# A change to a kernel

A Trainium2 kernel in raw Bass. Each change is traced through the code before it is run; then its result is given, and at the end why.

## The inputs

The reference program's inputs, by name, type and shape:

~~~text
L0_attn_hidden_states: float32 [8, 512, 512]
L0_attn_w_q: float32 [512, 512]
L0_attn_w_kv: float32 [64, 512]
L0_attn_w_proj: float32 [512, 512]
L0_attn_b_proj: float32 [512]
L0_ffn_gate_w: float32 [32, 512]
L0_ffn_gate_bias: float32 [32]
L0_ffn_fc1_w: float32 [256, 512]
L0_ffn_fc2_w: float32 [512, 256]
L0_ffn_w1: float32 [32, 256, 256]
L0_ffn_w2: float32 [32, 256, 256]
L0_ffn_shared_up_w: float32 [1024, 512]
L0_ffn_shared_down_w: float32 [512, 1024]
~~~

## The kernel

This version passes the check below. Parts that the changes do not touch are left out, as marked.

~~~python
import numpy as np
import concourse.bass as bass
from concourse import mybir
from contextlib import ExitStack
F32 = mybir.dt.float32
F32R = mybir.dt.float32r
U32 = mybir.dt.uint32
I32 = mybir.dt.int32
ALU = mybir.AluOpType
ACT = mybir.ActivationFunctionType
AX = mybir.AxisListType
P = 128
B, S, D = 8, 512, 512
T = B * S
TB = S // P
G = T // P
KC = D // P
NH, HD = 16, 32
LAT, INTER, E = 256, 256, 32
NG, GE = 4, 8
TOPG, TOPK = 2, 8
SH = 1024
LC, IC, SC = LAT // P, INTER // P, SH // P
ROUTED_SCALE = 2.5
EPS = 1e-5
FG = LAT + E
FULL_TILES = T * TOPK // P
SLOT_TILES = FULL_TILES + E
SLOTS = SLOT_TILES * P
ROW = LAT + E + 1
SPARE = P
BIG = 3.0e38
BASE = 16
WIDTHS = dict(ident=P, tri=P, mask=S, cosq=S, sinq=S, cosk=S, sink=S, token=G, earlier=NG * NG, tile=3, lane=1, spare=1)
COL, _at = {}, 0
for _n, _w in WIDTHS.items():
    COL[_n] = slice(_at, _at + _w)
    _at += _w
NCONST = _at
def at(i, per, n):
    return i * per + (BASE + n)
def three(pe, out, lhs, rhs, first, last):
    (lh, ll), (rh, rl) = lhs, rhs
# ... lines 44 to 128 stand in the diff
            pool.wait_ge(zero_made, 1)
            for a in sums:
                pool.dma_start(a.rearrange("(g p) l -> p g l", p=P),
                               zero[:, :].unsqueeze(1).broadcast_to([P, G + 1, LAT])).then_inc(zeroed, 16)
# ... lines 133 to 239 stand in the diff
                dve.wait_ge(chain, linked[0])
            def grouped(a):
                return a[:, :, :].rearrange("p g (n e) -> p (g n) e", e=GE)
            def per_group(a):
                return a[:, :, :].rearrange("p g n -> p (g n)")
            nc.vector.memset(ones[:, :], 1.0).then_inc(ones_made, 1)
            dve.wait_ge(exp_made, 1)
            dve.wait_ge(b_in, 16)
            link(nc.vector.tensor_scalar(score[:, :, :], score[:, :, :], 1.0, None, ALU.add))
            link(nc.vector.reciprocal(score[:, :, :], score[:, :, :]))
            link(nc.vector.tensor_tensor(biased[:, :, :], score[:, :, :],
                                         bia[:, :].unsqueeze(1).broadcast_to([P, G, E]), ALU.add))
            link(nc.vector.tensor_reduce(per_group(first_g), grouped(biased), AX.X, ALU.max))
# ... lines 253 to 284 left out
            dve.sem_inc(picked_made, 1)
# ... lines 286 to 291 left out
            dve.wait_ge(counted, 2)
# ... lines 293 to 341 left out
            nc.vector.tensor_copy(expert_i[:, :], expert_f[:, :]).then_inc(expert_made, 1)
NSLOT = NH + 1
HC = NH // KC
SHALF = S // 2
ROWS = [3, 2, 1, 0]
SPC = [0, 128, 384, 768]
NSP = 10 * P
PTC = {0: (0, 0), 1: (512, 128), 3: (896, 384), 2: (1024, 256)}
def q_slot(n):
    return (n - 1) * HC
Q_AT = {q_slot(n): n for n in range(1, KC)}
U_ORDER = []
for _s in range(NH):
    U_ORDER.append(f"up{_s}")
    if _s in Q_AT:
        U_ORDER.append(f"q{Q_AT[_s]}")
U_ORDER += ["q0", "kv", "vt"]
QK_AT = {"q1": 0, "q2": 1, "q3": 2, "q0": 3, "kv": 4}
# ... lines 360 to 395 stand in the diff
            return ctx.enter_context(nc.sbuf_tensor(name, shape, dt))
        def sem(name):
            return ctx.enter_context(nc.semaphore(name))
        def pb(name):
            return ctx.enter_context(nc.psum_tensor(name, [P, S], F32))
        ident = cst[:, COL["ident"]]
        mask = cst[:, COL["mask"]]
        tables = {"q": (cst[:, COL["cosq"]], cst[:, COL["sinq"]]), "k": (cst[:, COL["cosk"]], cst[:, COL["sink"]])}
        (wq_hi, wq_lo), (wkv_hi, wkv_lo), (up_hi, up_lo), (down_hi, down_lo) = [
            [w.rearrange("p (c n) -> p c n", c=c) for w in pair]
            for pair, c in ((wq, KC), (wkv, KC), (wup, KC), (wdown, SC))]
        xh = sb("m_xh", [P, KC, S], F32R)
# ... lines 408 to 417 left out
        low = sb("m_low", [P, 2, TB])
        total = sb("m_total", [P, 2, TB])
        inv = sb("m_inv", [P, 2, TB])
        pt = sb("m_pt", [P, 2, NSP])
# ... lines 422 to 438 left out
        qk_copied, hi_made = sem("m_qk_copied"), sem("m_hi_made")
        exp_done, relu_made, sqhi_made = sem("m_exp_done"), sem("m_relu_made"), sem("m_sqhi_made")
        ta_out, o_out = sem("m_ta_out"), sem("m_o_out")
        rot_step, rotated, lo_made, v_made = sem("m_rot_step"), sem("m_rotated"), sem("m_lo_made"), sem("m_v_made")
# ... lines 443 to 452 left out
        block = ctx.enter_context(nc.Block())
# ... lines 454 to 541 left out
            def high(b, name):
                act.wait_ge(rotated, at(b, NQK, QK_AT[name] + 1))
                if name == "kv":
                    act.wait_ge(s_done, at(b, NH * TB, NH * TB))
                    nc.scalar.activation(ks[:, :], kv[0:96, :], ACT.Copy).then_inc(hi_made, 1)
                else:
                    c = int(name[1:])
                    bb, cc = before(b if c else b + 1, c)
                    act.wait_ge(qs_in[cc % 2], stacked(bb, cc))
                    nc.scalar.activation(qhi[:, :], q[:, :], ACT.Copy).then_inc(hi_made, 1)
# ... lines 552 to 608 left out
        def _(dve):
# ... lines 610 to 656 left out
            with dve.Fori(0, B) as b:
# ... lines 658 to 690 left out
                def add_result(k):
# ... lines 692 to 696 left out
                    for i in range(2):
                        r_ = res[:, 2 * (k % 2) + i, :]
                        last = nc.vector.tensor_tensor(r_, psY[i][:, :], r_, ALU.add)
# ... lines 700 to 731 left out
        def _(pe):
# ... lines 733 to 766 left out
            with pe.Fori(0, B) as b:
# ... lines 768 to 834 left out
                def attention_result(k):
                    pe.wait_ge(y_out, at(b, 4, k + 2))
                    for i in range(2):
                        tok = slice((2 * k + i) * P, (2 * k + i + 1) * P)
                        for c in range(KC):
                            mm = pe.matmul(psY[i][:, :], ot[:, c, tok], wproj[:, c, :], start=(c == 0), stop=(c == KC - 1))
                    mm.then_inc(y_done, 1)
# ... lines 842 to 861 left out
                pe.wait_ge(o_out, at(b, KC, KC))
# ... lines 863 to 867 left out
NR = 8
NY = 4
def experts(nc, w1, w2, cst, experts_dram, xs, sums):
    with ExitStack() as ctx:
        def sb(name, shape, dt=F32):
            return ctx.enter_context(nc.sbuf_tensor(name, shape, dt))
        def sem(name):
            return ctx.enter_context(nc.semaphore(name))
        def pb(name):
            return ctx.enter_context(nc.psum_tensor(name, [P, S], F32))
        ident = cst[:, COL["ident"]]
        W = LC * INTER
        w1_sb = sb("e_w1", [P, E * W])
        w2_sb = sb("e_w2", [P, E * W])
        table = sb("e_table", [1, 3 * P], I32)
        row = [sb(f"e_row{u}", [P, ROW]) for u in range(NR)]
        xt = [sb(f"e_xt{u}", [P, LAT]) for u in range(2)]
        relu = [sb(f"e_relu{u}", [P, INTER]) for u in range(2)]
        ht = [sb(f"e_ht{u}", [P, INTER]) for u in range(2)]
        y = [sb(f"e_y{u}", [P, LAT]) for u in range(NY)]
        psX, psH, psT, psY = ([pb(f"e_ps{n}{u}") for u in range(2)] for n in "XHTY")
        w_in = [sem("e_w1_in"), sem("e_w2_in")]
        table_in = sem("e_table_in")
        passed = sem("e_passed")
        row_in = [sem(f"e_row_in{u}") for u in range(NR)]
        x_turned, h_done, h_turned, y_done = sem("e_x_turned"), sem("e_h_done"), sem("e_h_turned"), sem("e_y_done")
# ... lines 894 to 912 stand in the diff
            return i * (16 * NR // 2) + 16 * (u // 2 + 1)
        def first(i, u, n):
            return isinstance(i, int) and i * NR + u < n
        @block.sync
        def _(sp):
            sp.dma_start(table[:, :], experts_dram.rearrange("(a n) -> a n", a=1)).then_inc(table_in, 16)
            def load(i, u):
                if not first(i, u, NR):
                    sp.wait_ge(added[u % 2], sums_done(i, u - NR))
                sp.dma_start(row[u][:, :], xs[bass.ds(i * NR * P + u * P, P), :]).then_inc(row_in[u], 16)
            for u in range(NR):
                load(0, u)
            for k in range(4):
                cols = slice(k * E * W // 4, (k + 1) * E * W // 4)
                sp.dma_start(w1_sb[:, cols], w1[:, cols]).then_inc(w_in[0], 16)
            with sp.Fori(1, SLOT_TILES // NR) as i:
                for u in range(NR):
                    load(i, u)
        @block.scalar
        def _(act):
            for s_ in (xt_made, ht_made):
                act.sem_inc(s_, BASE)
            for k in range(4):
                cols = slice(k * E * W // 4, (k + 1) * E * W // 4)
                act.dma_start(w2_sb[:, cols], w2[:, cols]).then_inc(w_in[1], 16)
            def turned_x(i, u):
                act.wait_ge(x_turned, num(i, u, 1))
                act.wait_ge(h_done, num(i, u, -1))
                nc.scalar.activation(xt[u % 2][:, :], psX[u % 2][:, 0:LAT], ACT.Copy).then_inc(xt_made, 1)
            def turned_h(i, u):
# ... lines 943 to 949 stand in the diff
                dve.sem_inc(s_, BASE)
            dve.wait_ge(table_in, 16)
            def rectify(i, u):
                dve.wait_ge(h_done, num(i, u, 1))
                dve.wait_ge(h_turned, num(i, u, -1))
                nc.vector.tensor_scalar(relu[u % 2][:, :], psH[u % 2][:, 0:INTER], 0.0, None, ALU.max).then_inc(relu_made, 1)
            def weigh(i, u):
                e = dve.value_load(table[0:1, bass.ds(i * NR + u, 1)], min_val=0, max_val=E - 1)
                dve.wait_ge(y_done, num(i, u, 1))
                if not first(i, u, NY):
# ... lines 960 to 966 stand in the diff
                pool.wait_ge(y_made, num(i, u, 1))
                if not first(i, u, 2):
                    pool.wait_ge(added[u % 2], sums_done(i, u - 2))
                pool.sem_inc(passed, 1)
# ... lines 971 to 977 stand in the diff
        def _(pe):
            for s_ in (x_turned, h_done, h_turned, y_done):
                pe.sem_inc(s_, BASE)
            pe.wait_ge(table_in, 16)
            def turn_x(i, u):
                pe.wait_ge(row_in[u % NR], i * 16 + (16 if u >= 0 else 0))
                pe.wait_ge(xt_made, num(i, u, -1))
                for c in range(LC):
                    mm = pe.transpose(psX[u % 2][:, c * P:(c + 1) * P], row[u % NR][:, c * P:(c + 1) * P], ident)
                mm.then_inc(x_turned, 1)
            expert = {}
            def load_expert(i, u):
                expert[u % NR] = pe.value_load(table[0:1, bass.ds(i * NR + u, 1)], min_val=0, max_val=E - 1)
            def product(i, u, w, out, lhs, out_free, lhs_made, done):
# ... lines 992 to 994 left out
                for c in range(LC):
                    mm = pe.matmul(out[u % 2][:, 0:INTER], lhs[u % 2][:, c * P:(c + 1) * P],
                                   w[:, bass.ds(e * W + c * INTER, INTER)], start=(c == 0), stop=(c == LC - 1))
                mm.then_inc(done, 1)
            def hidden(i, u):
                if first(i, u, 1):
                    pe.wait_ge(w_in[0], 64)
                product(i, u, w1_sb, psH, xt, relu_made, xt_made, h_done)
            def turn_h(i, u):
                pe.wait_ge(relu_made, num(i, u, 1))
                pe.wait_ge(ht_made, num(i, u, -1))
                for c in range(IC):
                    mm = pe.transpose(psT[u % 2][:, c * P:(c + 1) * P], relu[u % 2][:, c * P:(c + 1) * P], ident)
                mm.then_inc(h_turned, 1)
            def result(i, u):
# ... lines 1010 to 1016 stand in the diff
        def sb(name, shape, dt=F32):
            return ctx.enter_context(nc.sbuf_tensor(name, shape, dt))
        def sem(name):
            return ctx.enter_context(nc.semaphore(name))
        ident = cst[:, COL["ident"]]
        w = sb("c_w", [P, LC, D])
        a, z = ([sb(f"c_{n}{u}", [P, LAT]) for u in range(R)] for n in "az")
        y = [sb(f"c_y{u}", [P, LAT]) for u in range(2)]
        yt = [sb(f"c_yt{u}", [P, LAT]) for u in range(2)]
        part = [sb(f"c_part{u}", [P, D]) for u in range(R)]
        psT, psO = ([ctx.enter_context(nc.psum_tensor(f"c_ps{n}{u}", [P, S], F32)) for u in range(2)] for n in "TO")
        w_in = sem("c_w_in")
        sums_in, part_in, saved = ([sem(f"c_{n}{u}") for u in range(R)] for n in ("sums_in", "part_in", "saved"))
        y_made, turned, yt_made, done, added = (sem(f"c_{n}") for n in ("y_made", "turned", "yt_made", "done", "added"))
        block = ctx.enter_context(nc.Block())
        @block.sync
        def _(sp):
            sp.dma_start(w[:, :, :].rearrange("p c n -> p (c n)"), fc2).then_inc(w_in, 16)
            for s_ in saved:
                sp.sem_inc(s_, 16 * BASE)
            with sp.Fori(0, G // R) as i:
                for u in range(R):
                    rows = bass.ds(i * R * P + u * P, P)
                    sp.wait_ge(y_made, at(i, R, u + 1 - R))
                    sp.dma_start(a[u][:, :], sums[0][rows, :]).then_inc(sums_in[u], 16)
                    sp.dma_start(z[u][:, :], sums[1][rows, :]).then_inc(sums_in[u], 16)
                    sp.wait_ge(saved[u], i * 16 + 16 * BASE)
                    sp.dma_start(part[u][:, :], partial[rows, :]).then_inc(part_in[u], 16)
        @block.scalar
        def _(act):
            act.sem_inc(yt_made, BASE)
            with act.Fori(0, G // R) as i:
                for u in range(R):
                    act.wait_ge(turned, at(i, R, u + 1))
                    act.wait_ge(done, at(i, R, u - 1))
                    nc.scalar.activation(yt[u % 2][:, :], psT[u % 2][:, 0:LAT], ACT.Copy).then_inc(yt_made, 1)
                    act.wait_ge(added, at(i, R, u + 1))
                    act.dma_start(out[bass.ds(i * R * P + u * P, P), :], part[u][:, :]).then_inc(saved[u], 16)
            for u in range(R):
                act.wait_ge(saved[u], 16 * (BASE + G // R))
        @block.vector
        def _(dve):
            dve.sem_inc(y_made, BASE)
            dve.sem_inc(added, BASE)
            with dve.Fori(0, G // R) as i:
                for u in range(R):
                    dve.wait_ge(sums_in[u], i * 32 + 32)
                    dve.wait_ge(turned, at(i, R, u - 1))
                    nc.vector.tensor_tensor(y[u % 2][:, :], a[u][:, :], z[u][:, :], ALU.add).then_inc(y_made, 1)
                    dve.wait_ge(done, at(i, R, u + 1))
                    dve.wait_ge(part_in[u], i * 16 + 16)
                    nc.vector.tensor_tensor(part[u][:, :], psO[u % 2][:, :], part[u][:, :], ALU.add).then_inc(added, 1)
        @block.tensor
        def _(pe):
            pe.sem_inc(turned, BASE)
            pe.sem_inc(done, BASE)
            pe.wait_ge(w_in, 16)
            with pe.Fori(0, G // R) as i:
                for u in range(R):
                    pe.wait_ge(y_made, at(i, R, u + 1))
                    pe.wait_ge(yt_made, at(i, R, u - 1))
                    for c in range(LC):
                        mm = pe.transpose(psT[u % 2][:, c * P:(c + 1) * P], y[u % 2][:, c * P:(c + 1) * P], ident)
                    mm.then_inc(turned, 1)
                    pe.wait_ge(yt_made, at(i, R, u + 1))
                    pe.wait_ge(added, at(i, R, u - 1))
                    for c in range(LC):
                        mm = pe.matmul(psO[u % 2][:, :], yt[u % 2][:, c * P:(c + 1) * P], w[:, c, :],
                                       start=(c == 0), stop=(c == LC - 1))
                    mm.then_inc(done, 1)
# ... lines 1087 to 1111 left out
def build(nc, x, w_fc1_gate, gate_bias, wq, wkv, wproj, bproj, wup, wdown, w1, w2, wfc2, consts, out):
    xnt_hi = nc.dram_tensor("xnt_hi", (B + 1, P, KC, S), F32, kind="Internal").ap()
    xnt_lo = nc.dram_tensor("xnt_lo", (B + 1, P, KC, S), F32, kind="Internal").ap()
    xlat = nc.dram_tensor("xlat", (T, LAT), F32, kind="Internal").ap()
    slot_rows = nc.dram_tensor("slot_rows", (SLOTS, ROW), F32, kind="Internal").ap()
    experts_dram = nc.dram_tensor("tile_experts", (3 * P,), I32, kind="Internal").ap()
    sums = [nc.dram_tensor(f"sums{u}", (T + SPARE, LAT), F32, kind="Internal").ap() for u in range(2)]
    partial = nc.dram_tensor("partial", (T, D), F32, kind="Internal").ap()
    with ExitStack() as ctx:
        cst = ctx.enter_context(nc.sbuf_tensor("cst", [P, NCONST], F32))
        with ExitStack() as inner:
            def sb(name, shape, dt=F32):
                return inner.enter_context(nc.sbuf_tensor(name, shape, dt))
            weights_sb = sb("weights", [P, G, E])
            slots_sb = sb("slots", [P, G, TOPK], U32)
            pads_sb = sb("pads", [P, E], U32)
            with nc.semaphore("cst_in") as cst_in, nc.Block() as block:
                @block.sync
# ... lines 1130 to 1146 stand in the diff
        combine(nc, wfc2, cst, sums, partial, out)
def columns(w, chunks):
    return np.ascontiguousarray(w.reshape(chunks, P, -1).transpose(1, 0, 2).reshape(P, -1))
def per_expert(w):
    w = w.transpose(0, 2, 1).reshape(E, LC, P, -1)
    return np.ascontiguousarray(w.transpose(2, 0, 1, 3).reshape(P, -1))
# ... lines 1153 to 1181 left out
~~~

## The check

Each version is built for the chip and then run in the instruction-level simulator with its race detector on. The run must end, and the outputs must be finite and agree with the reference within bounds. A version can fail by a data race, a semaphore race, a deadlock, NaN or inf, wrong values, a read of memory that it has not written, or a refusal by the build. The simulator fills memory that was never written with NaN and refuses most reads of bytes that still belong to an earlier tile. The race detector takes semaphore waits and drains, with what follows from them, as order. Queue order serves between TensorE's matmuls and transposes, except in the row-tile case below; on another engine it does not order a compute instruction's write after an earlier compute instruction's read, whatever the distance. It also counts as data races, when nothing orders them, two engines on one PSUM bank and 32-partition quadrant, reads included; two matmuls from different row tiles of one tiling mode into one bank and quadrant; and two Pool instructions in which different Q7 cores both read or both write the same 16 partitions, the cores being counted from each operand's start partition. A wait on an engine's compute instruction covers its earlier compute instructions. Most reads of SBUF or PSUM bytes last written under another tensor's name are refused, padding included.

## Change 1, to the kernel above

~~~diff
--- before.py
+++ after.py
@@ -44,85 +44,83 @@
     pe.matmul(out, ll, rh, start=first, stop=False)
     pe.matmul(out, lh, rl, start=False, stop=False)
     return pe.matmul(out, lh, rh, start=False, stop=last)
-def front(nc, x, fc1g, bias, xnt_hi, xnt_lo, xlat, cst, weights_sb, slots_sb, pads_sb, experts_dram, sums):
+def pipeline(eng, stages, turns, per):
+    for s in range(per):
+        for lag, step in stages:
+            if s >= lag:
+                step(0, s - lag)
+    with eng.Fori(1, turns) as i:
+        for s in range(per):
+            for lag, step in stages:
+                step(i, s - lag)
+    for s in range(max(lag for lag, _ in stages)):
+        for lag, step in stages:
+            if s < lag:
+                step(turns, s - lag)
+def front(nc, x, fc1g, xnt_hi, xnt_lo, xlat, cst, logits, sums):
     with ExitStack() as ctx:
         def sb(name, shape, dt=F32):
             return ctx.enter_context(nc.sbuf_tensor(name, shape, dt))
         def sem(name):
             return ctx.enter_context(nc.semaphore(name))
+        R = 2
         zero = sb("f_zero", [P, LAT])
         ident = cst[:, COL["ident"]]
         wst = sb("f_wst", [P, KC, FG])
         whi = sb("f_whi", [P, KC, FG], F32R)
         wlo = sb("f_wlo", [P, KC, FG], F32R)
-        bia = sb("f_bias", [P, E])
-        xt = sb("f_xt", [P, TB, D])
+        xt = [sb(f"f_xt{u}", [P, TB, D]) for u in range(R)]
         xn = sb("f_xn", [P, TB, D])
-        hi = sb("f_hi", [P, KC, S], F32R)
-        lo = sb("f_lo", [P, KC, S], F32R)
-        xl = sb("f_xl", [P, TB, FG])
+        hi = [sb(f"f_hi{u}", [P, KC, S], F32R) for u in range(R)]
+        lo = [sb(f"f_lo{u}", [P, KC, S], F32R) for u in range(R)]
+        xl = [sb(f"f_xl{u}", [P, TB, FG]) for u in range(R)]
         stats = sb("f_stats", [P, TB, 6])
         mv = sb("f_mv", [P, TB, 2])
         veps = sb("f_veps", [P, TB])
         half = sb("f_half", [P, TB])
         tmp = sb("f_tmp", [P, TB])
         rstd = sb("f_rstd", [P, TB])
-        logits = sb("f_logits", [P, G, E])
-        score = sb("f_score", [P, G, E])
-        biased = sb("f_biased", [P, G, E])
-        equal = sb("f_equal", [P, G, E])
-        other = sb("f_other", [P, G, E])
-        picked = sb("f_picked", [P, G, E])
-        first_g = sb("f_first", [P, G, NG])
-        second_g = sb("f_second", [P, G, NG])
-        twice_g = sb("f_twice", [P, G, NG])
-        beats = sb("f_beats", [P, G, NG, NG])
-        ties = sb("f_ties", [P, G, NG, NG])
-        top8 = sb("f_top8", [P, G, TOPK])
-        token_sum = sb("f_token_sum", [P, G])
-        ones = sb("f_ones", [P, P])
-        before = [sb(f"f_before{i}", [P, G, E]) for i in range(2)]
-        count = sb("f_count", [P, E])
-        count_i = sb("f_count_i", [P, E], I32)
-        tiles = [sb(f"f_tiles{i}", [P, E]) for i in range(2)]
-        start = sb("f_start", [P, E])
-        end = sb("f_end", [P, E])
-        pad = [sb(f"f_pad{i}", [P, E]) for i in range(2)]
-        owner = sb("f_owner", [P, 3, E])
-        expert_f = sb("f_expert_f", [P, 3])
-        expert_i = sb("f_expert_i", [P, 3], I32)
         pt = [ctx.enter_context(nc.psum_tensor(f"f_pt{c}", [P, S], F32)) for c in range(KC)]
         pf = [ctx.enter_context(nc.psum_tensor(f"f_pf{i}", [P, S], F32)) for i in range(TB)]
         passed = sem("f_passed")
-        w_in, b_in = sem("f_w_in"), sem("f_b_in")
-        x_in = [sem(f"f_x_in{i}") for i in range(TB)]
+        w_in = sem("f_w_in")
+        x_in = [sem(f"f_x_in{u}") for u in range(R)]
         chain = sem("f_dve_chain")
         whi_made, wlo_made = sem("f_whi_made"), sem("f_wlo_made")
         veps_made, half_made = sem("f_veps_made"), sem("f_half_made")
         xn_made, xnt_done = sem("f_xn_made"), sem("f_xnt_done")
         hi_made, lo_made = sem("f_hi_made"), sem("f_lo_made")
         fc_done, xl_made, lg_made = sem("f_fc_done"), sem("f_xl_made"), sem("f_lg_made")
-        xnt_saved, xl_saved = sem("f_xnt_saved"), sem("f_xl_saved")
-        exp_made, picked_made, counted = sem("f_exp_made"), sem("f_picked_made"), sem("f_counted")
-        copied = sem("f_copied")
+        xnt_saved = [sem(f"f_xnt_saved{u}") for u in range(R)]
+        xl_saved = [sem(f"f_xl_saved{u}") for u in range(R)]
         zero_made, zeroed = sem("f_zero_made"), sem("f_zeroed")
-        ones_made, expert_made, expert_saved = sem("f_ones_made"), sem("f_expert_made"), sem("f_expert_saved")
         block = ctx.enter_context(nc.Block())
+        def after(i, u, per, n):
+            return i * (R * per) + (u * per + BASE + n)
+        def stored(i, u):
+            return i * 32 + (32 * (u // R + 1) + (32 if u % R == 0 else 0))
+        def xl_stored(i, u):
+            return i * 16 + 16 * (u // R + 1)
+        def first(i):
+            return isinstance(i, int) and i == 0
         @block.sync
         def _(sp):
             sp.dma_start(wst[:, :, :], fc1g).then_inc(w_in, 16)
-            sp.dma_start(bia[:, :], bias.partition_broadcast(P)).then_inc(b_in, 16)
-            with sp.Fori(0, B) as b:
-                for i in range(TB):
-                    sp.wait_ge(xn_made, at(b, TB, i + 1 - TB))
-                    sp.dma_start(xt[:, i, :], x[bass.ds(b * S + i * P, P), :]).then_inc(x_in[i], 16)
-            sp.wait_ge(xnt_saved, 16 * (BASE + 2 * B))
-            sp.dma_start(xnt_hi[B], xnt_hi[0]).then_inc(copied, 16)
-            sp.dma_start(xnt_lo[B], xnt_lo[0]).then_inc(copied, 16)
-            sp.wait_ge(copied, 32)
-            sp.wait_ge(expert_made, 1)
-            sp.dma_start(experts_dram.rearrange("(p q) -> p q", p=P), expert_i[:, :]).then_inc(expert_saved, 16)
-            sp.wait_ge(expert_saved, 16)
+            def load(i, u):
+                if not first(i):
+                    sp.wait_ge(xn_made, after(i, u - R, TB, TB))
+                sp.dma_start(xt[u][:, :, :], x[bass.ds(i * R * S + u * S, S), :].rearrange("(i p) d -> p i d", p=P)
+                             ).then_inc(x_in[u], 16)
+            def store_halves(i, u):
+                sp.wait_ge(lo_made, after(i, u, KC, KC))
+                for b in [i * R + u] + ([B] if first(i) and u == 0 else []):
+                    for half_of, to in ((hi, xnt_hi), (lo, xnt_lo)):
+                        sp.dma_start(to[bass.ds(b, 1)].rearrange("a p c s -> (a p) c s"),
+                                     half_of[u % R][:, :, :].bitcast(F32)).then_inc(xnt_saved[u % R], 16)
+            pipeline(sp, ((0, load), (2, store_halves)), B // R, R)
+            for u in range(R):
+                sp.wait_ge(xnt_saved[u], stored(B // R - 1, u))
+                sp.wait_ge(xl_saved[u], xl_stored(B // R - 1, u))
         @block.gpsimd
         def _(pool):
             nc.gpsimd.memset(zero[:, :], 0.0).then_inc(zero_made, 1)
@@ -133,107 +131,180 @@
             pool.wait_ge(zeroed, 16 * len(sums))
         @block.scalar
         def _(act):
-            act.sem_inc(hi_made, BASE)
-            act.sem_inc(xnt_saved, 16 * BASE)
-            act.sem_inc(xl_saved, 16 * BASE)
-            act.sem_inc(half_made, BASE)
-            act.sem_inc(xl_made, BASE)
+            for s_ in (hi_made, half_made, xl_made):
+                act.sem_inc(s_, BASE)
             act.wait_ge(w_in, 16)
             nc.scalar.activation(whi[:, :, :], wst[:, :, :], ACT.Copy).then_inc(whi_made, 1)
-            with act.Fori(0, B) as b:
-                act.wait_ge(veps_made, at(b, 1, 1))
+            def root(i, u):
+                act.wait_ge(veps_made, after(i, u, 1, 1))
                 nc.scalar.activation(half[:, :], veps[:, :], ACT.Sqrt, scale=0.25).then_inc(half_made, 1)
-                act.wait_ge(xnt_done, at(b, TB, TB))
-                act.wait_ge(xnt_saved, b * 32 + 16 * BASE)
-                act.wait_ge(fc_done, at(b, TB, 0))
+            def high(i, u):
+                act.wait_ge(xnt_done, after(i, u, TB, TB))
+                if not first(i):
+                    act.wait_ge(xnt_saved[u % R], stored(i, u - R))
+                act.wait_ge(fc_done, after(i, u - R, TB, TB))
                 for c in range(KC):
-                    nc.scalar.activation(hi[:, c, :], pt[c][:, :], ACT.Copy).then_inc(hi_made, 1)
-                act.wait_ge(xl_saved, b * 16 + 16 * BASE)
-                act.wait_ge(lg_made, at(b, TB, 0))
-                for i in range(TB):
-                    act.wait_ge(fc_done, at(b, TB, i + 1))
-                    nc.scalar.activation(xl[:, i, :], pf[i][:, 0:FG], ACT.Copy).then_inc(xl_made, 1)
-                act.wait_ge(lo_made, at(b, KC, KC))
-                act.dma_start(xnt_hi[bass.ds(b, 1)].rearrange("a p c s -> (a p) c s"),
-                              hi[:, :, :].bitcast(F32)).then_inc(xnt_saved, 16)
-                act.dma_start(xnt_lo[bass.ds(b, 1)].rearrange("a p c s -> (a p) c s"),
-                              lo[:, :, :].bitcast(F32)).then_inc(xnt_saved, 16)
-                act.wait_ge(xl_made, at(b, TB, TB))
-                act.dma_start(xlat[bass.ds(b * S, S), :].rearrange("(i p) l -> p i l", p=P),
-                              xl[:, :, 0:LAT]).then_inc(xl_saved, 16)
-            act.wait_ge(lg_made, at(B, TB, 0))
-            nc.scalar.activation(score[:, :, :], logits[:, :, :], ACT.Exp, scale=-1.0).then_inc(exp_made, 1)
-            act.wait_ge(xnt_saved, 16 * (BASE + 2 * B))
-            act.wait_ge(xl_saved, 16 * (BASE + B))
+                    nc.scalar.activation(hi[u % R][:, c, :], pt[c][:, :], ACT.Copy).then_inc(hi_made, 1)
+            def latent(i, u):
+                if not first(i):
+                    act.wait_ge(xl_saved[u % R], xl_stored(i, u - R))
+                act.wait_ge(lg_made, after(i, u - R, TB, TB))
+                for t in range(TB):
+                    act.wait_ge(fc_done, after(i, u, TB, t + 1))
+                    nc.scalar.activation(xl[u % R][:, t, :], pf[t][:, 0:FG], ACT.Copy).then_inc(xl_made, 1)
+                act.wait_ge(xl_made, after(i, u, TB, TB))
+                act.dma_start(xlat[bass.ds(i * R * S + u * S, S), :].rearrange("(i p) l -> p i l", p=P),
+                              xl[u % R][:, :, 0:LAT]).then_inc(xl_saved[u % R], 16)
+            pipeline(act, ((0, root), (1, high), (2, latent)), B // R, R)
         @block.tensor
         def _(pe):
             pe.sem_inc(xnt_done, BASE)
             pe.sem_inc(fc_done, BASE)
-            pe.wait_ge(wlo_made, 1)
-            with pe.Fori(0, B) as b:
-                pe.wait_ge(lo_made, at(b, KC, 0))
-                for i in range(TB):
-                    pe.wait_ge(xn_made, at(b, TB, i + 1))
+            def turn(i, u):
+                pe.wait_ge(lo_made, after(i, u, KC, 0))
+                for t in range(TB):
+                    pe.wait_ge(xn_made, after(i, u, TB, t + 1))
                     for c in range(KC):
-                        mm = pe.transpose(pt[c][:, i * P:(i + 1) * P], xn[:, i, c * P:(c + 1) * P], ident)
+                        mm = pe.transpose(pt[c][:, t * P:(t + 1) * P], xn[:, t, c * P:(c + 1) * P], ident)
                     mm.then_inc(xnt_done, 1)
-                pe.wait_ge(lo_made, at(b, KC, KC))
-                for i in range(TB):
-                    pe.wait_ge(xl_made, at(b, TB, i + 1 - TB))
+            def multiply(i, u):
+                if first(i) and u == 0:
+                    pe.wait_ge(wlo_made, 1)
+                pe.wait_ge(lo_made, after(i, u, KC, KC))
+                for t in range(TB):
+                    pe.wait_ge(xl_made, after(i, u - 1, TB, t + 1))
                     for c in range(KC):
-                        tok = slice(i * P, (i + 1) * P)
-                        mm = three(pe, pf[i][:, 0:FG], (hi[:, c, tok], lo[:, c, tok]), (whi[:, c, :], wlo[:, c, :]),
-                                   c == 0, c == KC - 1)
+                        tok = slice(t * P, (t + 1) * P)
+                        mm = three(pe, pf[t][:, 0:FG], (hi[u % R][:, c, tok], lo[u % R][:, c, tok]),
+                                   (whi[:, c, :], wlo[:, c, :]), c == 0, c == KC - 1)
                     mm.then_inc(fc_done, 1)
+            pipeline(pe, ((1, turn), (2, multiply)), B // R, R)
+        @block.vector
+        def _(dve):
+            for s_ in (veps_made, xn_made, lo_made, lg_made, chain):
+                dve.sem_inc(s_, BASE)
+            NC = 3 * TB
+            def statistics(i, u):
+                dve.wait_ge(x_in[u], i * 16 + 16)
+                for t in range(TB):
+                    nc.vector.bn_stats(stats[:, t, :], xt[u][:, t, :]).then_inc(chain, 1)
+                dve.wait_ge(chain, after(i, u, NC, 4))
+                dve.wait_ge(xn_made, after(i, u, TB, 0))
+                dve.sem_inc(passed, 1)
+                for t in range(TB):
+                    nc.vector.bn_aggr(mv[:, t, :], stats[:, t, :]).then_inc(chain, 1)
+                dve.wait_ge(chain, after(i, u, NC, 8))
+                nc.vector.tensor_scalar(veps[:, :], mv[:, :, 1], EPS, None, ALU.add).then_inc(veps_made, 1)
+            def normalise(i, u):
+                dve.wait_ge(half_made, after(i, u, 1, 1))
+                dve.wait_ge(veps_made, after(i, u, 1, 1))
+                nc.vector.reciprocal(tmp[:, :], half[:, :]).then_inc(chain, 1)
+                dve.wait_ge(chain, after(i, u, NC, 9))
+                nc.vector.tensor_tensor(tmp[:, :], tmp[:, :], veps[:, :], ALU.mult).then_inc(chain, 1)
+                dve.wait_ge(chain, after(i, u, NC, 10))
+                nc.vector.scalar_tensor_tensor(out=tmp[:, :], in0=tmp[:, :], scalar=0.25, in1=half[:, :],
+                                               op0=ALU.mult, op1=ALU.add).then_inc(chain, 1)
+                dve.wait_ge(chain, after(i, u, NC, 11))
+                nc.vector.reciprocal(rstd[:, :], tmp[:, :]).then_inc(chain, 1)
+                dve.wait_ge(chain, after(i, u, NC, 12))
+                for t in range(TB):
+                    dve.wait_ge(xnt_done, after(i, u, TB, t + 1 - TB))
+                    nc.vector.tensor_scalar(xn[:, t, :], xt[u][:, t, :], mv[:, t, 0:1], rstd[:, t:t + 1],
+                                            ALU.subtract, ALU.mult).then_inc(xn_made, 1)
+            def low(i, u):
+                dve.wait_ge(fc_done, after(i, u - R, TB, TB))
+                if not first(i):
+                    dve.wait_ge(xnt_saved[u % R], stored(i, u - R))
+                for c in range(KC):
+                    dve.wait_ge(hi_made, after(i, u, KC, c + 1))
+                    nc.vector.tensor_tensor(lo[u % R][:, c, :], pt[c][:, :], hi[u % R][:, c, :].bitcast(F32),
+                                            ALU.subtract).then_inc(lo_made, 1)
+            def copy_logits(i, u):
+                for t in range(TB):
+                    dve.wait_ge(xl_made, after(i, u, TB, t + 1))
+                    nc.vector.tensor_copy(logits[:, bass.ds(i * R * TB + (u * TB + t), 1), :],
+                                          xl[u % R][:, t:t + 1, LAT:FG]).then_inc(lg_made, 1)
+            dve.wait_ge(whi_made, 1)
+            nc.vector.tensor_tensor(wlo[:, :, :], wst[:, :, :], whi[:, :, :].bitcast(F32), ALU.subtract).then_inc(wlo_made, 1)
+            pipeline(dve, ((0, statistics), (1, low), (0, normalise), (2, copy_logits)), B // R, R)
+def routing(nc, bias, cst, logits, weights_sb, slots_sb, pads_sb, experts_dram, halves, proj_in_sb, wproj):
+    with ExitStack() as ctx:
+        def sb(name, shape, dt=F32):
+            return ctx.enter_context(nc.sbuf_tensor(name, shape, dt))
+        def sem(name):
+            return ctx.enter_context(nc.semaphore(name))
+        R, W = 4, 2048
+        pieces = []
+        for dram, hi, lo in halves:
+            for a in range(0, hi.shape[1], W):
+                z = min(hi.shape[1], a + W)
+                pieces.append((dram[:, a:z], hi[:, a:z], lo[:, a:z], z - a))
+        stage = sb("r_stage", [P, R, W])
+        bia = sb("r_bias", [P, E])
+        score = sb("r_score", [P, G, E])
+        biased = sb("r_biased", [P, G, E])
+        equal = sb("r_equal", [P, G, E])
+        other = sb("r_other", [P, G, E])
+        picked = sb("r_picked", [P, G, E])
+        first_g = sb("r_first", [P, G, NG])
+        second_g = sb("r_second", [P, G, NG])
+        twice_g = sb("r_twice", [P, G, NG])
+        beats = sb("r_beats", [P, G, NG, NG])
+        ties = sb("r_ties", [P, G, NG, NG])
+        top8 = sb("r_top8", [P, G, TOPK])
+        token_sum = sb("r_token_sum", [P, G])
+        ones = sb("r_ones", [P, P])
+        before = [sb(f"r_before{i}", [P, G, E]) for i in range(2)]
+        count = sb("r_count", [P, E])
+        count_i = sb("r_count_i", [P, E], I32)
+        tiles = [sb(f"r_tiles{i}", [P, E]) for i in range(2)]
+        start = sb("r_start", [P, E])
+        end = sb("r_end", [P, E])
+        pad = [sb(f"r_pad{i}", [P, E]) for i in range(2)]
+        owner = sb("r_owner", [P, 3, E])
+        expert_f = sb("r_expert_f", [P, 3])
+        expert_i = sb("r_expert_i", [P, 3], I32)
+        pt = [ctx.enter_context(nc.psum_tensor(f"r_pt{c}", [P, S], F32)) for c in range(4)]
+        landed = [sem(f"r_landed{r}") for r in range(R)]
+        hi_made, lo_made, proj_in = sem("r_hi_made"), sem("r_lo_made"), sem("r_proj_in")
+        chain, b_in, exp_made, picked_made = sem("r_dve_chain"), sem("r_b_in"), sem("r_exp_made"), sem("r_picked_made")
+        counted, ones_made = sem("r_counted"), sem("r_ones_made")
+        expert_made, expert_saved = sem("r_expert_made"), sem("r_expert_saved")
+        block = ctx.enter_context(nc.Block())
+        @block.sync
+        def _(sp):
+            sp.dma_start(bia[:, :], bias.partition_broadcast(P)).then_inc(b_in, 16)
+            for k, (dram, hi, lo, n) in enumerate(pieces):
+                if k >= R:
+                    sp.wait_ge(lo_made, k - R + 1)
+                sp.dma_start(stage[:, k % R, 0:n], dram).then_inc(landed[k % R], 16)
+            sp.dma_start(proj_in_sb, wproj).then_inc(proj_in, 16)
+            sp.wait_ge(expert_made, 1)
+            sp.dma_start(experts_dram.rearrange("(p q) -> p q", p=P), expert_i[:, :]).then_inc(expert_saved, 16)
+            sp.wait_ge(expert_saved, 16)
+            sp.wait_ge(proj_in, 16)
+        @block.gpsimd
+        def _(pool):
+            for k, (dram, hi, lo, n) in enumerate(pieces):
+                pool.wait_ge(hi_made, k + 1)
+                nc.gpsimd.tensor_tensor(lo, stage[:, k % R, 0:n], hi.bitcast(F32), ALU.subtract).then_inc(lo_made, 1)
+        @block.scalar
+        def _(act):
+            nc.scalar.activation(score[:, :, :], logits[:, :, :], ACT.Exp, scale=-1.0).then_inc(exp_made, 1)
+            for k, (dram, hi, lo, n) in enumerate(pieces):
+                act.wait_ge(landed[k % R], 16 * (k // R + 1))
+                nc.scalar.activation(hi, stage[:, k % R, 0:n], ACT.Copy).then_inc(hi_made, 1)
+        @block.tensor
+        def _(pe):
             pe.wait_ge(picked_made, 1)
             pe.wait_ge(ones_made, 1)
-            pe.wait_ge(lo_made, at(B, KC, 0))
             for h in range(2):
                 half_g = slice(h * G // 2, (h + 1) * G // 2)
                 pe.matmul(pt[h][:, :], cst[:, COL["tri"]], picked[:, half_g, :], start=True, stop=True)
                 pe.matmul(pt[2 + h][:, :], ones[:, :], picked[:, half_g, :], start=True, stop=True).then_inc(counted, 1)
         @block.vector
         def _(dve):
-            dve.sem_inc(veps_made, BASE)
-            dve.sem_inc(xn_made, BASE)
-            dve.sem_inc(lo_made, BASE)
-            dve.sem_inc(lg_made, BASE)
-            dve.wait_ge(whi_made, 1)
-            nc.vector.tensor_tensor(wlo[:, :, :], wst[:, :, :], whi[:, :, :].bitcast(F32), ALU.subtract).then_inc(wlo_made, 1)
-            with dve.Fori(0, B) as b:
-                for i in range(TB):
-                    dve.wait_ge(x_in[i], b * 16 + 16)
-                    nc.vector.bn_stats(stats[:, i, :], xt[:, i, :]).then_inc(chain, 1)
-                dve.wait_ge(chain, b * 12 + 4)
-                dve.sem_inc(passed, 1)
-                for i in range(TB):
-                    nc.vector.bn_aggr(mv[:, i, :], stats[:, i, :]).then_inc(chain, 1)
-                dve.wait_ge(chain, b * 12 + 8)
-                nc.vector.tensor_scalar(veps[:, :], mv[:, :, 1], EPS, None, ALU.add).then_inc(veps_made, 1)
-                dve.wait_ge(half_made, at(b, 1, 1))
-                dve.wait_ge(veps_made, at(b, 1, 1))
-                nc.vector.reciprocal(tmp[:, :], half[:, :]).then_inc(chain, 1)
-                dve.wait_ge(chain, b * 12 + 9)
-                nc.vector.tensor_tensor(tmp[:, :], tmp[:, :], veps[:, :], ALU.mult).then_inc(chain, 1)
-                dve.wait_ge(chain, b * 12 + 10)
-                nc.vector.scalar_tensor_tensor(out=tmp[:, :], in0=tmp[:, :], scalar=0.25, in1=half[:, :],
-                                               op0=ALU.mult, op1=ALU.add).then_inc(chain, 1)
-                dve.wait_ge(chain, b * 12 + 11)
-                nc.vector.reciprocal(rstd[:, :], tmp[:, :]).then_inc(chain, 1)
-                dve.wait_ge(chain, b * 12 + 12)
-                for i in range(TB):
-                    dve.wait_ge(xnt_done, at(b, TB, i + 1 - TB))
-                    nc.vector.tensor_scalar(xn[:, i, :], xt[:, i, :], mv[:, i, 0:1], rstd[:, i:i + 1],
-                                            ALU.subtract, ALU.mult).then_inc(xn_made, 1)
-                for c in range(KC):
-                    dve.wait_ge(hi_made, at(b, KC, c + 1))
-                    nc.vector.tensor_tensor(lo[:, c, :], pt[c][:, :], hi[:, c, :].bitcast(F32),
-                                            ALU.subtract).then_inc(lo_made, 1)
-                for i in range(TB):
-                    dve.wait_ge(xl_made, at(b, TB, i + 1))
-                    nc.vector.tensor_copy(logits[:, bass.ds(b * TB + i, 1), :],
-                                          xl[:, i:i + 1, LAT:FG]).then_inc(lg_made, 1)
-            linked = [B * 12]
+            linked = [0]
             def link(ins):
                 linked[0] += 1
                 ins.then_inc(chain, 1)
@@ -360,36 +431,6 @@
 NQK = len(QK_AT)
 NU = len(U_ORDER)
 U_AT = {n: k for k, n in enumerate(U_ORDER)}
-def split_weights(nc, parts):
-    with ExitStack() as ctx:
-        W = 2048
-        pieces = []
-        for dram, hi, lo in parts:
-            n = hi.shape[1]
-            for a in range(0, n, W):
-                pieces.append((dram[:, a:min(n, a + W)], hi[:, a:min(n, a + W)], lo[:, a:min(n, a + W)], min(W, n - a)))
-        R = 4
-        stage = ctx.enter_context(nc.sbuf_tensor("w_stage", [P, R, W], F32))
-        landed = [ctx.enter_context(nc.semaphore(f"w_landed{r}")) for r in range(R)]
-        hi_made = ctx.enter_context(nc.semaphore("w_hi_made"))
-        lo_made = ctx.enter_context(nc.semaphore("w_lo_made"))
-        block = ctx.enter_context(nc.Block())
-        @block.sync
-        def _(sp):
-            for k, (dram, hi, lo, n) in enumerate(pieces):
-                if k >= R:
-                    sp.wait_ge(lo_made, k - R + 1)
-                sp.dma_start(stage[:, k % R, 0:n], dram).then_inc(landed[k % R], 16)
-        @block.scalar
-        def _(act):
-            for k, (dram, hi, lo, n) in enumerate(pieces):
-                act.wait_ge(landed[k % R], 16 * (k // R + 1))
-                nc.scalar.activation(hi, stage[:, k % R, 0:n], ACT.Copy).then_inc(hi_made, 1)
-        @block.vector
-        def _(dve):
-            for k, (dram, hi, lo, n) in enumerate(pieces):
-                dve.wait_ge(hi_made, k + 1)
-                nc.vector.tensor_tensor(lo, stage[:, k % R, 0:n], hi.bitcast(F32), ALU.subtract).then_inc(lo_made, 1)
 def middle(nc, x, bproj, xnt_hi, xnt_lo, xlat, wq, wkv, wproj, wup, wdown, cst, weights_sb, slots_sb, pads_sb, xs, partial):
     with ExitStack() as ctx:
         def sb(name, shape, dt=F32):
@@ -894,19 +935,6 @@
         xt_made, ht_made, relu_made, y_made = sem("e_xt_made"), sem("e_ht_made"), sem("e_relu_made"), sem("e_y_made")
         added = [sem(f"e_added{u}") for u in range(2)]
         block = ctx.enter_context(nc.Block())
-        def program(eng, stages):
-            for s in range(NR):
-                for lag, step in stages:
-                    if s >= lag:
-                        step(0, s - lag)
-            with eng.Fori(1, SLOT_TILES // NR) as i:
-                for s in range(NR):
-                    for lag, step in stages:
-                        step(i, s - lag)
-            for s in range(max(lag for lag, _ in stages)):
-                for lag, step in stages:
-                    if s < lag:
-                        step(SLOT_TILES // NR, s - lag)
         def num(i, u, n=0):
             return i * NR + (BASE + u + n)
         def sums_done(i, u):
@@ -943,7 +971,7 @@
                 act.wait_ge(h_turned, num(i, u, 1))
                 act.wait_ge(y_done, num(i, u, -1))
                 nc.scalar.activation(ht[u % 2][:, :], psT[u % 2][:, 0:INTER], ACT.Square).then_inc(ht_made, 1)
-            program(act, ((0, turned_x), (2, turned_h)))
+            pipeline(act, ((0, turned_x), (2, turned_h)), SLOT_TILES // NR, NR)
         @block.vector
         def _(dve):
             for s_ in (relu_made, y_made):
@@ -960,7 +988,7 @@
                     dve.wait_ge(added[u % 2], sums_done(i, u - NY))
                 nc.vector.tensor_scalar(y[u % NY][:, :], psY[u % 2][:, 0:LAT], row[u % NR][:, bass.ds(e + LAT, 1)], None,
                                         ALU.mult).then_inc(y_made, 1)
-            program(dve, ((1, rectify), (3, weigh)))
+            pipeline(dve, ((1, rectify), (3, weigh)), SLOT_TILES // NR, NR)
         @block.gpsimd
         def _(pool):
             def add(i, u):
@@ -971,7 +999,7 @@
                 pool.indirect_dma_start(out=sums[u % 2],
                                         out_offset=bass.IndirectOffsetOnAxis(ap=row[u % NR][:, ROW - 1:ROW].bitcast(U32), axis=0),
                                         in_=y[u % NY][:, :], in_offset=None, compute_op=ALU.add).then_inc(added[u % 2], 16)
-            program(pool, ((0, add),))
+            pipeline(pool, ((0, add),), SLOT_TILES // NR, NR)
             for u in range(2):
                 pool.wait_ge(added[u], 16 * SLOT_TILES // 2)
         @block.tensor
@@ -1010,7 +1038,7 @@
                 if first(i, u, 1):
                     pe.wait_ge(w_in[1], 64)
                 product(i, u, w2_sb, psY, ht, y_made, ht_made, y_done)
-            program(pe, ((1, load_expert), (3, load_expert), (0, turn_x), (1, hidden), (2, turn_h), (3, result)))
+            pipeline(pe, ((1, load_expert), (3, load_expert), (0, turn_x), (1, hidden), (2, turn_h), (3, result)), SLOT_TILES // NR, NR)
 def combine(nc, fc2, cst, sums, partial, out):
     R = 4
     with ExitStack() as ctx:
@@ -1130,17 +1158,15 @@
                 def _(sp):
                     sp.dma_start(cst[:, :], consts).then_inc(cst_in, 16)
                     sp.wait_ge(cst_in, 16)
-            front(nc, x, w_fc1_gate, gate_bias, xnt_hi, xnt_lo, xlat, cst, weights_sb, slots_sb, pads_sb, experts_dram, sums)
+            logits = sb("logits", [P, G, E])
+            front(nc, x, w_fc1_gate, xnt_hi, xnt_lo, xlat, cst, logits, sums)
             halves = {n: tuple(sb(f"{n}_{h}", [P, w.shape[1]], F32R) for h in ("hi", "lo"))
                       for n, w in (("wq", wq), ("wkv", wkv), ("wup", wup), ("wdown", wdown))}
             halves = {n: tuple(a[:, :] for a in pair) for n, pair in halves.items()}
             proj = sb("proj", [P, KC, D])
-            with nc.semaphore("proj_in") as proj_in, nc.Block() as block:
-                @block.sync
-                def _(sp):
-                    sp.dma_start(proj[:, :, :].rearrange("p c n -> p (c n)"), wproj).then_inc(proj_in, 16)
-                    sp.wait_ge(proj_in, 16)
-            split_weights(nc, [(w, *halves[n]) for n, w in (("wkv", wkv), ("wq", wq), ("wup", wup), ("wdown", wdown))])
+            routing(nc, gate_bias, cst, logits, weights_sb, slots_sb, pads_sb, experts_dram,
+                    [(w, *halves[n]) for n, w in (("wkv", wkv), ("wq", wq), ("wup", wup), ("wdown", wdown))],
+                    proj[:, :, :].rearrange("p c n -> p (c n)"), wproj)
             middle(nc, x, bproj, xnt_hi, xnt_lo, xlat, halves["wq"], halves["wkv"], proj, halves["wup"], halves["wdown"],
                    cst, weights_sb, slots_sb, pads_sb, slot_rows, partial)
         experts(nc, w1, w2, cst, experts_dram, slot_rows, sums)
~~~

### Trace

1. The diff in order.
- `pipeline(eng, stages, turns, per)` is a new module-level helper. It has a prologue, a `Fori(1, turns)` and an epilogue, and replaces `program` in `experts`.
- `front` loses its routing part. `xt`, `hi`, `lo` and `xl` become two slots each (R = 2), and `x_in`, `xnt_saved` and `xl_saved` become one semaphore per slot. New helpers are `after`, `stored`, `xl_stored` and `first`.
- `front`, SP: `load` takes a whole batch. `store_halves` moves the xnt stores here and is meant to write row B as well; the old DRAM-to-DRAM copy to row B goes, with its `copied` waits.
- `front`, ACT/PE/DVE: the bodies become stages with lags 0, 1 and 2. `chain` now starts at BASE.
- `routing` is a new block with weight splitting (subtract on Pool), the proj load and the routing maths. PSUM is `r_pt0..3`.
- `split_weights` is removed, the `experts` calls are renamed, and `build` allocates `logits` and calls `routing`.

2. Experts calls. `pipeline(..., SLOT_TILES // NR, NR)` has the same three loops as the removed `program`, with `per` = NR = 8 and `turns` = SLOT_TILES // NR. Lags there reach 3, below 8, so the trips are unchanged. This closes.

3. The helper in `front`, run by hand. `B // R` = 4 turns and `per` = 2.
- The prologue has s = 0, 1 and calls a stage only under `if s >= lag`. A stage of lag 0 gets (0,0) and (0,1). A stage of lag 1 gets (0,0). A stage of lag 2 gets nothing.
- The loop has i = 1, 2, 3 and calls lag 2 with u = -2, -1. These are batches 0,1, then 2,3, then 4,5.
- The epilogue calls lag 2 with (4,-2) and (4,-1), which are batches 6 and 7.
Every batch is covered once. A lag-2 stage, however, never sees i = 0 and never sees u = 0.

4. The first trips, numbered by `after(i, u, per, n)` = 2·per·i + u·per + 16 + n.
- DVE `statistics(0,0)` waits `x_in[0]` ≥ 16, then chain ≥ 20 and 24, with 4 `bn_stats` and 4 `bn_aggr` counted on top of BASE 16. `normalise` then waits 25, 26, 27 and 28. NC = 12 matches 4 + 4 + 4.
- Is `mv` overwritten by batch 1 while batch 0 reads it? `dve.wait_ge(xn_made, after(i, u, TB, 0))` gives 20 for batch 1, all four batch 0 `xn` writes. This closes it, and it covers `rstd` too.
- Does `xn` of batch 1 overwrite what PE still transposes? The wait is `xnt_done` ≥ after(0,1,4,t-3) = 17 + t, which is transpose group t of batch 0. Closed.

5. PSUM `pt` and `pf`. PE `turn` of batch 1 waits `lo_made` ≥ after(1,-1,4,0) = 20, all four `low` steps of batch 0. DVE had waited `hi_made` for each of them, so the ACT reads are over as well. `multiply` of batch 0 is (1,-2): `lo_made` ≥ 8 - 8 + 16 + 4 = 20, and `xl_made` ≥ 8 - 12 + 16 + t + 1, which is 13 to 16 and met by BASE. The banks are ordered.

6. PE's `if first(i) and u == 0: pe.wait_ge(wlo_made, 1)` sits in `multiply`, a lag-2 stage. By step 3 it is never emitted. Is `wlo` read unordered? The `wlo` subtract precedes DVE's first `lo_made` increment, and `multiply` waits on `lo_made`. A wait on an engine's compute instruction covers its earlier compute instructions, so the missing wait is harmless.

7. The same condition in SP's `store_halves`: `for b in [i * R + u] + ([B] if first(i) and u == 0 else [])`. The stage is registered as `(2, store_halves)`. Is the `[B]` branch ever taken? Batch 0 arrives as i = 1 in the loop with u = -2. There `first(i)` is false, since i is not the integer 0, and u is -2, not 0. The branch is never taken. Each store call issues exactly two DMAs, 32 counts on `xnt_saved[u % R]`, slot 0 included. Row B of `xnt_hi` and `xnt_lo` is never written.

8. Do the waits count the two missing stores? `stored(i, u)` returns `i * 32 + (32 * (u // R + 1) + (32 if u % R == 0 else 0))`. The extra 32 on even u stands for the row B stores.
- ACT `high(1,-1)`, batch 1, slot 1: `stored(1,-3)` = 32 + 32·(-2+1) + 0 = 0, met.
- ACT `high(1,0)`, batch 2, slot 0: `stored(1,-2)` = 32 + 32·(-1+1) + 32 = 64.
- DVE `low` of batch 2 asks for the same 64 on `xnt_saved[0]`.
Only `store_halves` increments `xnt_saved`; the ACT block's old `sem_inc(xnt_saved, 16 * BASE)` is gone, and its new list is `(hi_made, half_made, xl_made)`. Batch 0's store gives 32. The next slot-0 store is batch 2's, `store_halves(2,-2)`, which waits `lo_made` ≥ after(2,-2,4,4) = 28, i.e. `low` of batch 2 finished. That needs `high` of batch 2, which waits for 64. This is a cycle at 32.

9. Is the point reached on every schedule? In the loop's i = 1, s = 0:
- SP loads batch 2 after `xn_made` ≥ 20 and stores batch 0.
- ACT does `root` of batch 2, `high` of batch 1 and `latent` of batch 0, with `xl_saved[0]` ≥ 16 + 16·(-2+1) = 0 and `lg_made` ≥ 12, both met.
- DVE does statistics of batch 2, `low` of batch 1, `normalise` of batch 2 and `copy_logits` of batch 0.
At s = 1, ACT passes `root` of batch 3 once DVE has its statistics, and then stops at `xnt_saved[0]` ≥ 64. DVE stops in `low` of batch 2 on `xnt_saved[0]` or, were that met, on `hi_made`. PE stops waiting on `lo_made`. SP stores batch 1, which raises only `xnt_saved[1]`, and stops at batch 2's store. Nothing can release them.

10. Other causes before that point. `store_halves` reads `hi` and `lo` after `lo_made`, which follows `hi_made`. The slot reload of `xt` waits `xn_made`. The ACT DMA of `xl` waits `xl_made`. No unordered pair is found. Each x load is one DMA per slot, and the next into that slot is issued only after `xn_made`, hence after the earlier `x_in` wait, so counts do not mix.

11. Build. `front` holds 8 PSUM banks (4 `pt`, 4 `pf`) and `routing` 4. SBUF growth in `front` is about 33 KiB, in place of the removed routing tensors. The Pool subtract in `routing` has all operands in SBUF, which the Trainium skill's PSUM page requires of GpSimd. In `routing`, `stage` reuse waits `lo_made`, which follows `hi_made`, so both readers are covered.

12. Ranking. The cycle at `xnt_saved[0]`, 32 held against 64 asked, is certain on every schedule and comes in the first loop trip of `front`. The unwritten row B would matter only to a later block that the run never reaches. The forecast is that the kernel hangs.

Verdict before the run: it deadlocks (chance of passing: 3 in 100).

### Result

The version deadlocked.

~~~text
DeadlockException: Deadlock detected!
simulate(): machine quiescent with 5 timeline(s) still parked — deadlock:
  Core 0: SP waits for DVE, DVE waits for SP.
  The program has branches, so an instruction said to be still to come may never run.
  Core 0: SP is stuck at I-6776 (FusedRegOps, just before kernel.py:118): f_lo_made (Sem113) is 24 and must be >= 28. DVE I-756 (TensorTensor, kernel.py:220) adds 1 on each pass of its loop, and DVE is stuck in that loop at I-872; 11 more instructions would add to it.
  Core 0: DVE is stuck at I-872 (RegisterAlu, just before kernel.py:220): f_xnt_saved0 (Sem117) is 32 and must be >= 64. SP I-98 (DMACopy, kernel.py:118) adds 16 on each pass of its loop, and SP is stuck in that loop at I-6776; 3 more instructions would add to it.
  Core 0: ACT is stuck at I-227 (EventSemaphore, just before kernel.py:147): f_xnt_saved0 (Sem117) is 32 and must be >= 64. SP I-98 (DMACopy, kernel.py:118) adds 16 on each pass of its loop, and SP is stuck in that loop at I-6776; 3 more instructions would add to it.
  Core 0: PE is stuck at I-325 (RegisterAlu, just before kernel.py:168): f_lo_made (Sem113) is 24 and must be >= 28. DVE I-756 (TensorTensor, kernel.py:220) adds 1 on each pass of its loop, and DVE is stuck in that loop at I-872; 11 more instructions would add to it.
  ... the rest is left out
~~~

## Trying a fix

Steps 7 and 8 found it: DVE and ACT hold `f_xnt_saved0` at 32 of the 64 that `stored` asks, while SP and PE wait on `f_lo_made`, 24 of 28. The `[B]` stores must be emitted; lag 1 brings (0, 0) into the prologue. Step 6's skipped `wlo_made` wait is mended too.

~~~diff
--- before.py
+++ after.py
@@ -118,5 +118,5 @@
                         sp.dma_start(to[bass.ds(b, 1)].rearrange("a p c s -> (a p) c s"),
                                      half_of[u % R][:, :, :].bitcast(F32)).then_inc(xnt_saved[u % R], 16)
-            pipeline(sp, ((0, load), (2, store_halves)), B // R, R)
+            pipeline(sp, ((0, load), (1, store_halves)), B // R, R)
             for u in range(R):
                 sp.wait_ge(xnt_saved[u], stored(B // R - 1, u))
@@ -169,6 +169,4 @@
                     mm.then_inc(xnt_done, 1)
             def multiply(i, u):
-                if first(i) and u == 0:
-                    pe.wait_ge(wlo_made, 1)
                 pe.wait_ge(lo_made, after(i, u, KC, KC))
                 for t in range(TB):
@@ -179,4 +177,5 @@
                                    (whi[:, c, :], wlo[:, c, :]), c == 0, c == KC - 1)
                     mm.then_inc(fc_done, 1)
+            pe.wait_ge(wlo_made, 1)
             pipeline(pe, ((1, turn), (2, multiply)), B // R, R)
         @block.vector
~~~

The prologue now calls `store_halves(0, 0)`, which issues four DMAs: 64 on slot 0, and row B is written. The final waits, 160 and 128, match. The new risk is that SP waits for `low` of one batch before loading two batches on, but the next batch's load is already issued, so DVE can get there. `wlo_made` depends only on the weights. A fault in the left-out middle or in `routing` could still show. Chance of passing: 88 in 100.

The patched version passed the check.

The run confirms the cure (not run on a chip): row B is stored in the prologue and the waits on `xnt_saved` are met. The new lag also adds order on SP: it waits for `low` of one batch before it loads the batch two on. The `wlo_made` hunk was not tested alone and adds no order, since `turn` waits for `xn_made`, after the `wlo` subtract on DVE. In `latent`, `if not first(i)` is likewise always true, harmlessly.

## Why change 1 failed

The rule is in the code: a `wait_ge` must not ask for more than the increments that can come without that wait having passed. Before the change, ACT issued two xnt stores a batch, its wait counted 32 a batch above `16 * BASE`, and row B had its own copies under `copied`. A chip would hang too, since the cycle is independent of timing; the Trainium skill's "Debugging Trainium Hangs" page lists unsatisfiable semaphore waits as a cause of hangs.

The trace in hindsight. The forecast of a hang was right, and steps 7 and 8 decided it. PE's wait agrees with step 9. Step 11 is false in "about 33 KiB": the added slots are `xt` 8, `hi` 8, `lo` 8 and `xl` 4.5 KiB, 28.5 KiB in all; nothing rested on it. Step 6 is false in "DVE's first `lo_made` increment": that is the `sem_inc` of BASE, which precedes the `wlo` subtract. Its conclusion stands, since `multiply` of batch 0 asks for 20 and so waits for `low`, which follows the subtract. Row B of step 7 was indeed unwritten, but the lines that would read it are not printed and the failing run never got past `front`, so no second failure was shown.

To carry over. When loop bodies become lagged pipeline stages, list the (i, u) pairs each stage really receives. Then test every `first(i) and u == 0` branch against them, and count the increments that branch would add against the waits that assume it ran.
